# A change to a kernel

A Trainium2 kernel in raw Bass. Each change is traced through the code before it is run; then its result is given, and at the end why.

## The inputs

From the reference program:

~~~python
kernel_name = 'mk_decoder_postln_d1_seqx_r4_a7bde1'
~~~

The reference program's inputs, by name, type and shape:

~~~text
x: float32 [16, 100, 256]
ctx_1024: float32 [16, 361, 256]
L0_attn_Wq: float32 [256, 256]
L0_attn_bq: float32 [256]
L0_attn_Wk: float32 [256, 256]
L0_attn_bk: float32 [256]
L0_attn_Wv: float32 [256, 256]
L0_attn_bv: float32 [256]
L0_attn_Wo: float32 [256, 256]
L0_attn_bo: float32 [256]
L0_attn_Wd: float32 [64, 64]
L0_attn_bd: float32 [64]
L0_attn_Wg: float32 [64, 256]
L0_attn_bg: float32 [64]
L0_attn_Wgp: float32 [256, 64]
L0_attn_bgp: float32 [256]
L0_xattn_Wq: float32 [256, 256]
L0_xattn_bq: float32 [256]
L0_xattn_Wkv: float32 [256, 512]
L0_xattn_bkv: float32 [512]
L0_xattn_Wout: float32 [256, 256]
L0_xattn_bout: float32 [256]
L0_ffn_W_r: float32 [256, 256]
L0_ffn_W_k: float32 [256, 256]
L0_ffn_W_v: float32 [256, 256]
L0_ffn_mu_r: float32 [256]
L0_ffn_mu_k: float32 [256]
~~~

## The kernel

This version passes the check below. Parts that the changes do not touch are left out, as marked.

~~~python
import concourse.bass as bass
from concourse import mybir
from contextlib import ExitStack
F32 = mybir.dt.float32
F32R = mybir.dt.float32r
ACT = mybir.ActivationFunctionType
ALU = mybir.AluOpType
AX = mybir.AxisListType
B, S, D, SC = 16, 100, 256, 361
P = 128
C = D // P
SCP = SC + 1
H1, DH1 = 8, 32
HC1 = P // DH1
TOPK = max(int(S * 0.1), 1)
GATE = H1 * H1
H2, DH2 = 16, 16
NG = H2 // 2
KC = [(0, 128), (128, 128), (256, SC - 256)]
VW = 32
STACK = 3 * C
EPS = 1e-5
SCALE1 = float(DH1) ** -0.5
SCALE2 = float(DH2) ** -0.5
QSW = NG * 2 * S + 56
UNITS = 6
NPT = 3
SLOTS = 6
W_NAMES = ["q1", "k1", "v1", "o1", "q2", "k2", "v2", "o2", "r", "k", "v"]
VEC = {n: i for i, n in enumerate(
    ["bq1_0", "bq1_1", "bk1_0", "bk1_1", "bq2_0", "bq2_1", "bk2_0", "bk2_1",
     "mur_0", "mur_1", "muk_0", "muk_1", "bgp_0", "bgp_1", "bd", "bg"])}
NVEC = len(VEC)
ROWS = ["bv1", "bo1", "bv2", "bo2"]
def decoder_layer(nc, x, xT, ctxT, wpack, vecs, rows, wd, wg, wgp, consts, out):
    es = ExitStack()
    with es:
        def sb(name, shape, dt=F32):
            return es.enter_context(nc.sbuf_tensor(name, shape, dt))
        def sem(name):
            return es.enter_context(nc.semaphore(name))
        def two(make, name, *a):
            return [make(f"{name}{i}", *a) for i in range(2)]
        bank = [es.enter_context(nc.psum_tensor(f"bank{i}", [P, 512], F32)) for i in range(8)]
        w = sb("w", [P, len(W_NAMES), C, D])
        W = {n: w[:, i] for i, n in enumerate(W_NAMES)}
# ... lines 47 to 57 left out
        ROW = {n: rowb[:, i] for i, n in enumerate(ROWS)}
        mhalf = sb("mhalf", [P, 1])
        wkh, wkl, wvh, wvl = (sb(n, [P, C, D], F32R) for n in ("wkh", "wkl", "wvh", "wvl"))
        def v(name):
            return vec[:, VEC[name]:VEC[name] + 1]
# ... lines 63 to 83 left out
        p1 = two(sb, "p1", [S, H1, S])
        den1 = sb("den1", [S, H1])
        rden1 = two(sb, "rden1", [S, H1])
# ... lines 87 to 155 left out
        e1_ok, p1_ok, rden1_ok, pn_ok = (sem(n) for n in ("e1_ok", "p1_ok", "rden1_ok", "pn_ok"))
        pT_ps, pT_sb = sem("pT_ps"), sem("pT_sb")
        aT_ps, aT_sb = sem("aT_ps"), sem("aT_sb")
        d_ps, dmix_ok, mix_ok = sem("d_ps"), sem("dmix_ok"), sem("mix_ok")
        y1_ps, xbo_ok = sem("y1_ps"), sem("xbo_ok")
        ln1, ve1, rstd1 = sem("ln1"), sem("ve1"), sem("rstd1")
        x1T_ps, x1T_sb = sem("x1T_ps"), sem("x1T_sb")
# ... lines 163 to 189 left out
        N_W = 7
        def carry(eng):
            eng.sem_inc(carried, 1)
        block = es.enter_context(nc.Block())
        @block.sync
        def _(sp):
# ... lines 196 to 203 left out
            def load_x(b, par, reused):
                if reused:
                    sp.wait_ge(xbo_ok, b - 1)
                    carry(sp)
                sp.dma_start(xin[par][:], x[bass.ds(b, 1)].rearrange("a s d -> (a s) d")).then_inc(x_in[par], 16)
# ... lines 209 to 215 left out
            def stack_k(b, par, free):
                if free:
                    sp.wait_ge(pv_ok, 2 * UNITS * (b - 1))
                    carry(sp)
                for c in range(C):
                    sp.wait_ge(kl_ok, C * b + c + 1)
                    carry(sp)
                    for copy, src in enumerate((kh, kh, kl)):
                        sp.dma_start(ks[par][32 * copy:32 * copy + 32, 4 * c:4 * c + 4, :].bitcast(F32),
                                     src[:, c, :].bitcast(F32)).then_inc(ks_in[par], 16)
            def stack_q(b, par, free):
                if free:
                    sp.wait_ge(pv_ok, 2 * UNITS * (b - 1))
                    carry(sp)
                sp.wait_ge(ql_ok, b + 1)
                carry(sp)
                qv = qst[par][:, 0:NG * 2 * S].bitcast(F32).rearrange("p (c j q) -> p c j q", c=C, j=4)
                for c in range(C):
                    for copy, src in enumerate((qh, ql, qh)):
                        sp.dma_start(qv[32 * copy:32 * copy + 32, c],
                                     src[:, c].bitcast(F32).rearrange("p t q -> p (t q)")).then_inc(qs_in[par], 16)
            def max_row(b, par, half):
                sp.wait_ge(mrow_ok, 2 * b + half + 1)
                carry(sp)
                sp.dma_start(qst[par][96:97, half * 8 * S:(half + 1) * 8 * S].bitcast(F32)
                             .rearrange("p (h q) -> p h q", h=8), mrow[half][:].bitcast(F32)).then_inc(m_in[half], 16)
            def store(b, par):
                sp.wait_ge(ln3, 4 * (b + 1))
                carry(sp)
                sp.dma_start(out[bass.ds(b, 1)].rearrange("a s d -> (a s) d"), x3[par][:]).then_inc(out_done[par], 16)
            def load_ctx(b, par):
                sp.wait_ge(ctxl_ok, b - 1)
                carry(sp)
                sp.dma_start(ctxf[par][:], ctxT[bass.ds(b, 1)].rearrange("a p c s -> (a p) c s")
                             ).then_inc(ctx_in[par], 16)
            def window(b, par, prev2=True, nxt=True, nxt3=True):
                reused = not (isinstance(b, int) and b == 0)
                max_row(b, par, 0)
                if nxt:
                    stack_k(b + 1, 1 - par, reused)
                if prev2:
                    store(b - 2, par)
                if nxt:
                    stack_q(b + 1, 1 - par, reused)
                max_row(b, par, 1)
                if nxt3:
                    load_ctx(b + 3, 1 - par)
# ... lines 263 to 267 left out
            window(1, 1, prev2=False)
            with sp.Fori(0, (B - 6) // 2) as i:
                for k in range(2):
                    window(2 * i + 2 + k, k)
            window(B - 4, 0)
            window(B - 3, 1, nxt3=False)
            window(B - 2, 0, nxt3=False)
            window(B - 1, 1, nxt=False, nxt3=False)
            store(B - 2, 0)
            store(B - 1, 1)
# ... lines 278 to 280 left out
        def _(pool):
            pool.memset(ones_row[:], 1.0).then_inc(ones_ok, 1)
            pool.memset(mhalf[:], -0.5)
            def fetch_x(b, par, first):
                if first:
                    pool.wait_ge(xT_in, 16)
                else:
                    pool.wait_ge(v_ps, b - 1)
                pool.tensor_copy(xTb[par][:], xT_all[:, :, bass.ds(b * S, S)]).then_inc(xTb_ok, 1)
            def prepare_x(b, par, first):
                pool.wait_ge(x_in[par], 16 * (b // 2) + 16 if isinstance(b, int) else 8 * (b - par) + 16)
                if not first:
                    pool.wait_ge(ln1, 4 * (b - 2) + 1)
                pool.wait_ge(rows_ok, 2)
                pool.tensor_tensor(xbo[par][:], xin[par][:], ROW["bo1"][0:S], ALU.add).then_inc(xbo_ok, 1)
                if not first:
                    pool.wait_ge(mix_ok, b - 1)
                pool.wait_ge(gate_ok, C)
                pool.tensor_copy(gb[par][:], gate_all[:, :, bass.ds(b, 1)].rearrange("p c a -> p (c a)")
                                 ).then_inc(gb_ok, 1)
            def spread_keys(b, first):
                pool.wait_ge(qk_sb, 2 * C * (b + 1))
                if not first:
                    pool.wait_ge(s_ps, b)
                for c in range(C):
                    last = pool.tensor_tensor(kbd[:, c], kt[:, c:c + 1, :].broadcast_to([P, HC1, S]),
                                              quad_mask.rearrange("p (j a) -> p j a", a=1).broadcast_to([P, HC1, S]),
                                              ALU.mult)
                last.then_inc(kbd_ok, 1)
            def inv_std(n, ln, at, ve_s, rstd_s):
                pool.wait_ge(ln, at)
                carry(pool)
                pool.tensor_scalar(ve[:], mv[:, 1:2], EPS, None, ALU.add).then_inc(ve_s, 1)
                pool.wait_ge(ve_s, n + 1)
                pool.tensor_tensor(rstd[:], ve[:], mhalf[0:S], ALU.pow).then_inc(rstd_s, 1)
            def normalise(b, par):
                pool.wait_ge(rden1_ok, b + 1)
                pool.tensor_tensor(p1[par][:], p1[par][:],
                                   rden1[par][:].rearrange("p (h a) -> p h a", a=1).broadcast_to([S, H1, S]),
                                   ALU.mult).then_inc(pn_ok, 1)
            def s_window(b, par, prev=True, nxt=True):
                if nxt:
                    spread_keys(b + 1, False)
                if prev:
                    inv_std(b - 1, ln1, 4 * (b - 1) + 3, ve1, rstd1)
                normalise(b, par)
                if nxt:
                    prepare_x(b + 1, 1 - par, isinstance(b, int) and b == 0)
            fetch_x(0, 0, True)
            fetch_x(1, 1, True)
            prepare_x(0, 0, True)
            spread_keys(0, True)
            def s_full(b, par):
                s_window(b, par)
                fetch_x(b + 2, par, False)
            s_window(0, 0, prev=False)
            fetch_x(2, 0, False)
            with pool.Fori(0, (B - 4) // 2) as i:
                for k in range(2):
                    s_full(2 * i + 1 + k, (1 + k) % 2)
            s_full(B - 3, 1)
            s_window(B - 2, 0)
            s_window(B - 1, 1, nxt=False)
            inv_std(B - 1, ln1, 4 * (B - 1) + 3, ve1, rstd1)
            def ctx_low(b, par, first):
                pool.wait_ge(ctxh_ok, b + 1)
                pool.tensor_tensor(ctxl[:], ctxf[par][:], ctxh[:].bitcast(F32), ALU.subtract).then_inc(ctxl_ok, 1)
            def q_split(b, first):
                pool.wait_ge(qf_ok, b + 1)
                if not first:
                    pool.wait_ge(ql_ok, b)
                    pool.wait_ge(qh_ok, b)
                for c in range(C):
                    last = pool.tensor_tensor(qm[:, c], qf[:, c:c + 1, :].broadcast_to([P, 2, S]),
                                              pair_mask.rearrange("p (t a) -> p t a", a=1).broadcast_to([P, 2, S]),
                                              ALU.mult)
                last.then_inc(qm_ok, 1)
                pool.wait_ge(qm_ok, b + 1)
                pool.wait_ge(qh_ok, b + 1)
                pool.tensor_tensor(ql[:], qm[:], qh[:].bitcast(F32), ALU.subtract).then_inc(ql_ok, 1)
            def residual2(b, first):
                if not first:
                    pool.wait_ge(ln2, 4 * (b - 1) + 1)
                pool.tensor_tensor(xres[:], x1_all[:, bass.ds(b * D, D)], ROW["bo2"][0:S], ALU.add
                                   ).then_inc(xres_ok, 1)
            def x_window(b, par, prev=True, prev2=True, nxt=True, nxt2=True):
                if prev2:
                    n = b - 2
                    pool.wait_ge(x2T_ok, n + 1)
                    pool.wait_ge(xrk_ok, n) if not (isinstance(b, int) and b == 2) else None
                    pool.tensor_tensor(dx[:], x2T[:, :, 1:1 + S], x2T[:, :, 0:S], ALU.subtract).then_inc(dx_ok, 1)
                    pool.wait_ge(kr_ok, n + 1)
                    pool.tensor_tensor(ka[:], kr[:], kr[:], ALU.mult).then_inc(ka_ok, 1)
                    inv_std(n, ln3, 4 * n + 3, ve3, rstd3)
                if nxt:
                    q_split(b + 1, False)
                if prev:
                    residual2(b - 1, isinstance(b, int) and b == 1)
                    inv_std(b - 1, ln2, 4 * (b - 1) + 3, ve2, rstd2)
                if nxt2:
                    ctx_low(b + 2, par, False)
            def x_tail(n):
                pool.wait_ge(x2T_ok, n + 1)
                pool.wait_ge(xrk_ok, n)
                pool.tensor_tensor(dx[:], x2T[:, :, 1:1 + S], x2T[:, :, 0:S], ALU.subtract).then_inc(dx_ok, 1)
                pool.wait_ge(kr_ok, n + 1)
                pool.tensor_tensor(ka[:], kr[:], kr[:], ALU.mult).then_inc(ka_ok, 1)
                inv_std(n, ln3, 4 * n + 3, ve3, rstd3)
            pool.wait_ge(ln1, 4 * B)
            ctx_low(0, 0, True)
            q_split(0, True)
# ... lines 392 to 406 left out
        def _(act):
# ... lines 408 to 417 left out
            for c in range(C):
                act.activation(gate_all[:, c], bank[3][:, c * B:(c + 1) * B], ACT.Identity, bias=v(f"bgp_{c}")
                               ).then_inc(gate_ok, 1)
            def evac_qk(b, first):
                act.wait_ge(qk_ps, b + 1)
                if not first:
                    act.wait_ge(s_ps, b)
                    act.wait_ge(kbd_ok, b)
                for n, (dst, name) in enumerate(((qs, "bq1"), (kt, "bk1"))):
                    for c in range(C):
                        k = (n * C + c) * S
                        act.activation(dst[:, c], b_qk[:, k:k + S], ACT.Identity, bias=v(f"{name}_{c}")
                                       ).then_inc(qk_sb, 1)
            def evac_scores(b, par, first):
                for c in range(C):
                    act.wait_ge(s_ps, b + 1)
                    if not first:
                        act.wait_ge(p1_ok, b - 1)
                    act.activation(s_sb[par][:, HC1 * c:HC1 * c + HC1].rearrange("p h k -> p (h k)"),
                                   b_s[c][0:S, 0:HC1 * S], ACT.Copy).then_inc(s_ok, 1)
            def exps1(b, par, heads, first):
                act.wait_ge(negm_ok, b + 1)
                if not first:
                    act.wait_ge(p1_ok, b)
                for h in heads:
                    act.activation(e1[:, h], s_sb[par][:, h], ACT.Exp, bias=negm1[:, h:h + 1], scale=SCALE1
                                   ).then_inc(e1_ok, 1)
            def evac_pT(b, k, first):
                act.wait_ge(pT_ps, 2 * b + k + 1)
                if not first:
                    act.wait_ge(aT_ps, b)
                act.activation(pT1[:, HC1 * k:HC1 * k + HC1].rearrange("p h k -> p (h k)"),
                               b_pT[0:S, 0:HC1 * S], ACT.Copy).then_inc(pT_sb, 1)
            def evac_aT(b, first):
                act.wait_ge(aT_ps, b + 1)
                if not first:
                    act.wait_ge(mix_ok, b)
                act.activation(aT[:].rearrange("p c q -> p (c q)"), b_aT[:, 0:C * S], ACT.Copy).then_inc(aT_sb, 1)
            def evac_x1T(b):
                act.wait_ge(x1T_ps, b + 1)
                act.activation(x1T_all[:, :, bass.ds(b * S, S)], b_aT[:, 0:C * S].rearrange("p (c q) -> p c q", c=C),
                               ACT.Copy).then_inc(x1T_sb, 1)
            def s_window(b, par, prev=True, prev_first=False, nxt=True, first=False):
                if prev:
                    evac_pT(b - 1, 0, prev_first)
                    evac_pT(b - 1, 1, prev_first)
                exps1(b, par, range(H1), first)
                if nxt:
                    evac_qk(b + 1, False)
                if prev:
                    evac_aT(b - 1, prev_first)
                if nxt:
                    evac_scores(b + 1, 1 - par, isinstance(b, int) and b == 0)
                if prev:
                    evac_x1T(b - 1)
            evac_qk(0, True)
            evac_scores(0, 0, True)
            s_window(0, 0, prev=False, first=True)
            s_window(1, 1, prev_first=True)
            with act.Fori(0, (B - 4) // 2) as i:
                for k in range(2):
                    s_window(2 * i + 2 + k, k)
            s_window(B - 2, 0)
            s_window(B - 1, 1, nxt=False)
            evac_pT(B - 1, 0, False)
            evac_pT(B - 1, 1, False)
            evac_aT(B - 1, False)
            evac_x1T(B - 1)
            def k_high(b, par_prev, c, first):
                act.wait_ge(k_ps, C * b + c + 1)
                if not first and c == 0:
                    act.wait_ge(ks_in[par_prev], 16 * STACK * stacked(b - 1))
                act.activation(kh[:, c], b_m[c][:, 0:SCP], ACT.Identity, bias=v(f"bk2_{c}")).then_inc(kh_ok, 1)
            def stacked(b):
                return b // 2 + 1 if isinstance(b, int) else b // 2 + 1
            def q_full(b, first):
                act.wait_ge(q_ps, b + 1)
                if not first:
                    act.wait_ge(qm_ok, b)
                for c in range(C):
                    last = act.activation(qf[:, c], b_m[1][:, c * S:(c + 1) * S], ACT.Identity, bias=v(f"bq2_{c}"))
                last.then_inc(qf_ok, 1)
            def exp2(b, u, no_slot_wait=False):
                n = 2 * UNITS * b + u
                rows_n = KC[u % 3][1]
                act.wait_ge(t_ps, n + 1)
                if not no_slot_wait:
                    act.wait_ge(pv_ok, n - SLOTS + 1)
                act.activation(pe2[0:rows_n, u % SLOTS],
                               b_t[u % NPT][0:rows_n].rearrange("p (g q) -> p g q", g=2)[:, :, 0:2 * S],
                               ACT.Exp, scale=SCALE2).then_inc(exp_ok, 1)
            def neg_max(b, half, first):
                act.wait_ge(mT_ps, 2 * b + half + 1)
                if not first:
                    act.wait_ge(m_in[half], 16 * b)
                act.activation(mrow[half][:], b_m[0][0:8, 0:S], ACT.Copy, scale=-1.0).then_inc(mrow_ok, 1)
            def out_T(b, first):
                act.wait_ge(pv_ok, 2 * UNITS * (b + 1))
                if not first:
                    act.wait_ge(ot_ps, b)
                act.activation(oT[:].rearrange("p h q -> p (h q)"), b_o[:, 0:4 * S], ACT.Copy).then_inc(oT_ok, 1)
            def att_T(b, first):
                act.wait_ge(at_ps, b + 1)
                if not first:
                    act.wait_ge(y2_ps, b)
                act.activation(attT[:].rearrange("p c q -> p (c q)"), b_m[0][:, 0:C * S], ACT.Copy).then_inc(attT_ok, 1)
            def ffn_T(n, first):
                act.wait_ge(x2T_ps, n + 1)
                if first:
                    act.wait_ge(zeroed, 1)
                else:
                    act.wait_ge(xrk_ok, n)
                act.activation(x2T[:, :, 1:1 + S], b_m[0][:, 0:C * S].rearrange("p (c q) -> p c q", c=C),
                               ACT.Copy).then_inc(x2T_ok, 1)
            def ffn_rk(n, first):
                act.wait_ge(r_ps, n + 1)
                if not first:
                    act.wait_ge(sg_ok, n)
                act.activation(th[:], b_m[1][0:S, 0:D], ACT.Tanh, scale=0.5).then_inc(th_ok, 1)
                act.wait_ge(kf_ps, n + 1)
                if not first:
                    act.wait_ge(ka_ok, n)
                act.activation(kr[:].rearrange("p c q -> p (c q)"), b_m[0][:, 0:C * S], ACT.Relu).then_inc(kr_ok, 1)
            def x_window(b, par, prev=True, prev2=True, nxt=True):
                small = isinstance(b, int)
                if nxt:
# ... lines 544 to 574 left out
            x_window(3, 1)
            with act.Fori(0, (B - 6) // 2) as i:
                for k in range(2):
                    x_window(2 * i + 4 + k, k)
# ... lines 579 to 589 left out
        def _(pe):
# ... lines 591 to 605 left out
            pe.wait_ge(gate_ok, C)
            def project(b, par, first):
                if not first:
                    pe.wait_ge(qk_sb, 2 * C * b)
                pe.wait_ge(xTb_ok, b + 1)
                for n, name in enumerate(("q1", "k1")):
                    for c in range(C):
                        o = b_qk[:, (n * C + c) * S:(n * C + c + 1) * S]
                        for i in range(C):
                            last = pe.matmul(o, W[name][:, i, c * P:(c + 1) * P], xTb[par][:, i],
                                             start=(i == 0), stop=(i == C - 1))
                last.then_inc(qk_ps, 1)
                if not first:
                    pe.wait_ge(v_sb, b)
                for i in range(C):
                    last = pe.matmul(b_v[0:S, 0:D], xTb[par][:, i], W["v1"][:, i], start=(i == 0), stop=(i == C - 1))
                last.then_inc(v_ps, 1)
            def scores(b, par, first):
                pe.wait_ge(qk_sb, 2 * C * (b + 1))
                pe.wait_ge(kbd_ok, b + 1)
                if not first:
                    pe.wait_ge(s_ok, 2 * b)
                for c in range(C):
                    last = pe.matmul(b_s[c][0:S, 0:HC1 * S], qs[:, c], kbd[:, c].rearrange("p h k -> p (h k)"),
                                     start=True, stop=True)
                last.then_inc(s_ps, 1)
            def turn_probs(b, par, k, first):
                pe.wait_ge(pn_ok, b + 1)
                if not first:
                    pe.wait_ge(pT_sb, 2 * b + k)
                for h in range(HC1 * k, HC1 * k + HC1):
                    last = pe.transpose(b_pT[0:S, (h % HC1) * S:(h % HC1 + 1) * S], p1[par][:, h], ident[0:S, 0:S])
                last.then_inc(pT_ps, 1)
            def mix_values(b, par, first):
                pe.wait_ge(pT_sb, 2 * b + 2)
                pe.wait_ge(v_sb, b + 1)
                if not first:
                    pe.wait_ge(x1T_sb, b)
                for h in range(H1):
                    j, c = h % HC1, h // HC1
                    last = pe.matmul(b_aT[DH1 * j:DH1 * (j + 1), c * S:(c + 1) * S],
                                     v1[par][:, DH1 * h:DH1 * (h + 1)], pT1[:, h], start=True, stop=True)
                last.then_inc(aT_ps, 1)
            def distil(b, first):
                pe.wait_ge(aT_sb, b + 1)
                if not first:
                    pe.wait_ge(dmix_ok, b)
                pe.matmul(b_d[:, 0:C * S], wd_sb[:], aT[:].rearrange("p c q -> p (c q)"), start=True, stop=True
                          ).then_inc(d_ps, 1)
            def out1(b, first):
                pe.wait_ge(mix_ok, b + 1)
                if not first:
                    pe.wait_ge(ln1, 4 * (b - 1) + 1)
                for c in range(C):
                    last = pe.matmul(b_y[0:S, 0:D], mixT[:, c], W["o1"][:, c], start=(c == 0), stop=(c == C - 1))
                last.then_inc(y1_ps, 1)
            def turn_x1(b):
                pe.wait_ge(ln1, 4 * (b + 1))
                for c in range(C):
                    last = pe.transpose(b_aT[:, c * S:(c + 1) * S], x1b[:, c * P:(c + 1) * P], ident[0:S, 0:S])
                last.then_inc(x1T_ps, 1)
            def s_window(b, par, prev=True, prev_first=False, nxt=True):
                q = 1 - par
                if prev:
                    turn_probs(b - 1, q, 0, prev_first)
                if nxt:
                    project(b + 1, q, False)
                if prev:
                    turn_probs(b - 1, q, 1, False)
                    mix_values(b - 1, q, prev_first)
                if nxt:
                    scores(b + 1, q, False)
                if prev:
                    distil(b - 1, prev_first)
                    out1(b - 1, prev_first)
                    turn_x1(b - 1)
            project(0, 0, True)
            scores(0, 0, True)
            s_window(0, 0, prev=False)
            s_window(1, 1, prev_first=True)
            with pe.Fori(0, (B - 4) // 2) as i:
                for k in range(2):
                    s_window(2 * i + 2 + k, k)
            s_window(B - 2, 0)
            s_window(B - 1, 1, nxt=False)
            turn_probs(B - 1, 1, 0, False)
            turn_probs(B - 1, 1, 1, False)
            mix_values(B - 1, 1, False)
            distil(B - 1, False)
            out1(B - 1, False)
            turn_x1(B - 1)
            def split_product(o, pairs):
                todo = [(a, m) for wh, wl, xh, xl in pairs for a, m in ((wh, xh), (wh, xl), (wl, xh))]
                for n, (a, m) in enumerate(todo):
                    last = pe.matmul(o, a, m, start=(n == 0), stop=(n == len(todo) - 1))
                return last
            def proj_k(b, c, wait):
                if c == 0:
                    pe.wait_ge(ctxl_ok, b + 1)
                for s_, n_ in wait:
                    pe.wait_ge(s_, n_)
                co = slice(c * P, (c + 1) * P)
                split_product(b_m[c][:, 0:SCP], [(wkh[:, i, co], wkl[:, i, co], ctxh[:, i], ctxl[:, i])
                                                 for i in range(C)]).then_inc(k_ps, 1)
            def proj_v(b, part, wait):
                for s_, n_ in wait:
                    pe.wait_ge(s_, n_)
                for kc in ((0, 1), (2,))[part]:
                    k0, n = KC[kc]
                    o = b_m[part][0:n, (kc % 2) * D:(kc % 2 + 1) * D]
                    last = split_product(o, [(ctxh[:, i, k0:k0 + n], ctxl[:, i, k0:k0 + n], wvh[:, i], wvl[:, i])
                                             for i in range(C)])
                last.then_inc(v2_ps, 1)
            def head_max(b, par, h, first=False):
                n = H2 * b + h
                if h == 0:
                    pe.wait_ge(ks_in[par], 16 * STACK * (b // 2 + 1))
                    pe.wait_ge(qs_in[par], 16 * STACK * (b // 2 + 1))
                if not (first and h < 2):
                    pe.wait_ge(max_ok, n - 1)
                pe.matmul(b_max[h % 2][0:S, 0:SCP], qst[par][0:96, h * S:(h + 1) * S], ks[par][0:96, h // 2, :],
                          start=True, stop=True).then_inc(max_ps, 1)
            def turn_max(b, par, half, wait):
                pe.wait_ge(max_ok, H2 * b + 8 * half + 8)
                for s_, n_ in wait:
                    pe.wait_ge(s_, n_)
                pe.transpose(b_m[0][0:8, 0:S], m2[par][:, 8 * half:8 * half + 8], ident[0:S, 0:S]).then_inc(mT_ps, 1)
            def t_unit(b, par, u, first=False):
                n = 2 * UNITS * b + u
                gp, (k0, kn) = u // 3, KC[u % 3]
                if u % UNITS == 0:
                    pe.wait_ge(m_in[u // UNITS], 16 * (b + 1))
                if not (first and u < NPT):
                    pe.wait_ge(exp_ok, n - NPT + 1)
                for i in range(2):
                    g = 2 * gp + i
                    last = pe.matmul(b_t[u % NPT][0:kn, i * D:(i + 1) * D], ks[par][:, g, k0:k0 + kn],
                                     qst[par][:, g * 2 * S:g * 2 * S + D], start=True, stop=True)
                last.then_inc(t_ps, 1)
# ... lines 745 to 758 left out
            def proj_q(b, wait):
                for s_, n_ in wait:
                    pe.wait_ge(s_, n_)
                for c in range(C):
                    for i in range(C):
                        last = pe.matmul(b_m[1][:, c * S:(c + 1) * S], W["q2"][:, i, c * P:(c + 1) * P],
                                         x1T_all[:, i, bass.ds(b * S, S)], start=(i == 0), stop=(i == C - 1))
                last.then_inc(q_ps, 1)
            def turn_out(b, wait):
                pe.wait_ge(oT_ok, b + 1)
                for s_, n_ in wait:
                    pe.wait_ge(s_, n_)
                for k in range(4):
                    last = pe.transpose(b_m[0][0:S, k * P:(k + 1) * P], oT[:, k], ident)
                last.then_inc(ot_ps, 1)
            def turn_att(b):
                pe.wait_ge(att_ok, b + 1)
                av = att[:].rearrange("p h d -> p (h d)")
                for c in range(C):
                    last = pe.transpose(b_m[0][:, c * S:(c + 1) * S], av[:, c * P:(c + 1) * P], ident[0:S, 0:S])
                last.then_inc(at_ps, 1)
            def out2(b, wait):
                pe.wait_ge(attT_ok, b + 1)
                for s_, n_ in wait:
                    pe.wait_ge(s_, n_)
                for c in range(C):
                    last = pe.matmul(b_m[1][0:S, 0:D], attT[:, c], W["o2"][:, c], start=(c == 0), stop=(c == C - 1))
                last.then_inc(y2_ps, 1)
            def turn_x2(n, wait):
                pe.wait_ge(ln2, 4 * (n + 1))
                for s_, n_ in wait:
                    pe.wait_ge(s_, n_)
                for c in range(C):
                    last = pe.transpose(b_m[0][:, c * S:(c + 1) * S], x2[:, c * P:(c + 1) * P], ident[0:S, 0:S])
                last.then_inc(x2T_ps, 1)
            def ffn_in(n, wait):
                pe.wait_ge(xrk_ok, n + 1)
                for s_, n_ in wait:
                    pe.wait_ge(s_, n_)
                for i in range(C):
                    last = pe.matmul(b_m[1][0:S, 0:D], xr[:, i], W["r"][:, i], start=(i == 0), stop=(i == C - 1))
                last.then_inc(r_ps, 1)
                for c in range(C):
                    for i in range(C):
                        last = pe.matmul(b_m[0][:, c * S:(c + 1) * S], W["k"][:, i, c * P:(c + 1) * P], xk[:, i],
                                         start=(i == 0), stop=(i == C - 1))
                last.then_inc(kf_ps, 1)
            def ffn_out(n):
                pe.wait_ge(ka_ok, n + 1)
                pe.wait_ge(th_ok, n + 1)
                for i in range(C):
                    last = pe.matmul(b_m[1][0:S, 0:D], ka[:, i], W["v"][:, i], start=(i == 0), stop=(i == C - 1))
                last.then_inc(f_ps, 1)
            def x_window(b, par, prev=True, prev2=True, nxt=True):
                first = isinstance(b, int) and b == 0
                pfirst = isinstance(b, int) and b == 1
# ... lines 815 to 883 left out
                turn_max(b, par, 1, [(attT_ok, b)] if prev else [(mrow_ok, 2 * b + 1)])
            pe.wait_ge(x1T_sb, B)
            pe.wait_ge(wsplit, 4)
            pe.wait_ge(zeroed, 2)
            pe.wait_ge(ln1, 4 * B)
            proj_k(0, 0, [])
            proj_k(0, 1, [])
# ... lines 891 to 918 left out
        def _(dve):
# ... lines 920 to 932 left out
            dve.wait_ge(gate_t, 1)
            dve.tensor_scalar(g1s[:], g1[:], 0.5, 0.5, ALU.mult, ALU.add).then_inc(gate_u, 1)
            dve.wait_ge(rows_ok, 2)
            dve.wait_ge(zeroed, 2)
            def values(b, par):
                dve.wait_ge(v_ps, b + 1)
                if not (isinstance(b, int) and b < 2):
                    dve.wait_ge(aT_ps, b - 1)
                dve.tensor_tensor(v1[par][:], b_v[0:S, 0:D], ROW["bv1"][0:S], ALU.add).then_inc(v_sb, 1)
            def distilled(b, par):
                dve.wait_ge(d_ps, b + 1)
                dve.scalar_tensor_tensor(dmix[:].rearrange("p c q -> p (c q)"), b_d[:, 0:C * S], v("bd"),
                                         aT[:].rearrange("p c q -> p (c q)"), ALU.add, ALU.subtract
                                         ).then_inc(dmix_ok, 1)
                dve.wait_ge(dmix_ok, b + 1)
                dve.wait_ge(gb_ok, b + 1)
                if not (isinstance(b, int) and b == 0):
                    dve.wait_ge(y1_ps, b)
                for c in range(C):
                    last = dve.scalar_tensor_tensor(mixT[:, c], dmix[:, c], gb[par][:, c:c + 1], aT[:, c],
                                                    ALU.mult, ALU.add)
                last.then_inc(mix_ok, 1)
            def stats(n, ln, y):
                dve.wait_ge(ln, 4 * n + 1)
                dve.bn_stats(st[:], y[:]).then_inc(ln, 1)
                dve.wait_ge(ln, 4 * n + 2)
                carry(dve)
                dve.bn_aggr(mv[:], st[:]).then_inc(ln, 1)
            def norm(n, ln, rstd_s, y, dst):
                dve.wait_ge(ln, 4 * n + 3)
                dve.wait_ge(rstd_s, n + 1)
                return dve.tensor_scalar(dst, y[:], mv[:, 0:1], rstd[:], ALU.subtract, ALU.mult)
            def residual1(b, par):
                dve.wait_ge(y1_ps, b + 1)
                dve.wait_ge(xbo_ok, b + 1)
                dve.tensor_tensor(y1[:], b_y[0:S, 0:D], xbo[par][:], ALU.add).then_inc(ln1, 1)
                stats(b, ln1, y1)
            def norm1(b):
                if not (isinstance(b, int) and b == 0):
                    dve.wait_ge(x1T_ps, b)
                norm(b, ln1, rstd1, y1, x1b[:])
                norm(b, ln1, rstd1, y1, x1_all[:, bass.ds(b * D, D)]).then_inc(ln1, 1)
            def s_window(b, par, prev=True, nxt=True):
                first = isinstance(b, int) and b == 0
                q = 1 - par
                dve.wait_ge(s_ok, 2 * b + 2)
                carry(dve)
                for h in range(H1):
                    last = dve.max(top1[:, h], s_sb[par][:, h])
                last.then_inc(top1_ok, 1)
                dve.wait_ge(top1_ok, b + 1)
                if not first:
                    dve.wait_ge(e1_ok, H1 * b)
                dve.tensor_scalar(negm1[:], top1[:, :, 0], -SCALE1, None, ALU.mult).then_inc(negm_ok, 1)
                for h in range(H1):
                    last = dve.match_replace(rest[:, h], top1[:, h], s_sb[par][:, h], -3.0e38)
                last.then_inc(rest_ok, 1)
                dve.wait_ge(rest_ok, b + 1)
                carry(dve)
                for h in range(H1):
                    last = dve.max(top2[:, h], rest[:, h])
                last.then_inc(top2_ok, 1)
                if prev:
                    distilled(b - 1, q)
                if nxt:
                    values(b + 1, q)
                dve.wait_ge(top2_ok, b + 1)
                dve.wait_ge(e1_ok, H1 * (b + 1))
                if not (isinstance(b, int) and b < 2):
                    dve.wait_ge(pT_ps, 2 * (b - 1))
                for h in range(H1):
                    last = dve.scalar_tensor_tensor(p1[par][:, h], s_sb[par][:, h],
                                                    top2[:, h, TOPK - 9:TOPK - 8], e1[:, h],
                                                    ALU.is_ge, ALU.mult, accum_out=den1[:, h:h + 1])
                    if prev and h == 3:
                        residual1(b - 1, q)
                last.then_inc(p1_ok, 1)
                dve.wait_ge(p1_ok, b + 1)
                dve.reciprocal(rden1[par][:], den1[:]).then_inc(rden1_ok, 1)
                if prev:
                    norm1(b - 1)
            values(0, 0)
            s_window(0, 0, prev=False)
            s_window(1, 1)
            with dve.Fori(0, (B - 4) // 2) as i:
                for k in range(2):
                    s_window(2 * i + 2 + k, k)
            s_window(B - 2, 0)
            dve.wait_ge(w_in, 16 * N_W)
            for hi, src in ((wkh, W["k2"]), (wvh, W["v2"])):
                dve.tensor_copy(hi[:], src).then_inc(wsplit, 1)
            dve.wait_ge(wsplit, 2)
            for hi, lo, src in ((wkh, wkl, W["k2"]), (wvh, wvl, W["v2"])):
                dve.tensor_tensor(lo[:], src, hi[:].bitcast(F32), ALU.subtract).then_inc(wsplit, 1)
            s_window(B - 1, 1, nxt=False)
            distilled(B - 1, 1)
            residual1(B - 1, 1)
            norm1(B - 1)
            def ctx_high(b, par, reuse):
                dve.wait_ge(ctx_in[par], 16 * (b // 2 + 1))
                if reuse:
                    dve.wait_ge(v2_ps, 2 * b)
                dve.tensor_copy(ctxh[:], ctxf[par][:]).then_inc(ctxh_ok, 1)
            def k_low(b, c):
                dve.wait_ge(kh_ok, C * b + c + 1)
                dve.scalar_tensor_tensor(kl[:, c], b_m[c][:, 0:SCP], v(f"bk2_{c}"), kh[:, c].bitcast(F32),
                                         ALU.add, ALU.subtract).then_inc(kl_ok, 1)
            def values2(b, par, part, reuse):
                dve.wait_ge(v2_ps, 2 * b + part + 1)
                if reuse:
                    dve.wait_ge(pv_ok, 2 * UNITS * (b - 1))
                for kc in ((0, 1), (2,))[part]:
                    n = KC[kc][1]
                    dve.tensor_tensor(vx[par][0:n, kc, :, 0:DH2],
                                      b_m[part][0:n, (kc % 2) * D:(kc % 2 + 1) * D].rearrange("p (h d) -> p h d", d=DH2),
                                      ROW["bv2"][0:n].rearrange("p (h d) -> p h d", d=DH2), ALU.add
                                      ).then_inc(v2_sb, 1)
            def q_high(b, par_prev, first):
                dve.wait_ge(qm_ok, b + 1)
                if not first:
                    dve.wait_ge(qs_in[par_prev], 16 * STACK * ((b - 1) // 2 + 1))
                dve.tensor_copy(qh[:], qm[:]).then_inc(qh_ok, 1)
            def head_max(b, par, h, first):
                n = H2 * b + h
                dve.wait_ge(max_ps, n + 1)
                if h == 0 and not first:
                    dve.wait_ge(mT_ps, 2 * (b - 1))
                dve.tensor_reduce(m2[par][:, h:h + 1], b_max[h % 2][0:S, 0:SC], AX.X, ALU.max).then_inc(max_ok, 1)
            def attention(b):
                dve.wait_ge(ot_ps, b + 1)
                ov = b_m[0][0:S, :].rearrange("p (h e) -> p h e", e=VW)
                dve.reciprocal(rden2[:], ov[:, :, DH2]).then_inc(rden2_ok, 1)
                dve.wait_ge(rden2_ok, b + 1)
                if not (isinstance(b, int) and b == 0):
                    dve.wait_ge(at_ps, b)
                dve.tensor_tensor(att[:], ov[:, :, 0:DH2],
                                  rden2[:].rearrange("p (h a) -> p h a", a=1).broadcast_to([S, H2, DH2]),
                                  ALU.mult).then_inc(att_ok, 1)
            def residual2(b):
                dve.wait_ge(y2_ps, b + 1)
                dve.wait_ge(xres_ok, b + 1)
                dve.tensor_tensor(y2[:], b_m[1][0:S, 0:D], xres[:], ALU.add).then_inc(ln2, 1)
                stats(b, ln2, y2)
            def norm2(b):
                if not (isinstance(b, int) and b == 0):
                    dve.wait_ge(x2T_ps, b)
                norm(b, ln2, rstd2, y2, x2[:]).then_inc(ln2, 1)
            def shift_mix(n):
                dve.wait_ge(dx_ok, n + 1)
                if not (isinstance(n, int) and n == 0):
                    dve.wait_ge(kf_ps, n)
                for c in range(C):
                    dve.scalar_tensor_tensor(xr[:, c], dx[:, c], v(f"mur_{c}"), x2T[:, c, 0:S], ALU.mult, ALU.add)
                    last = dve.scalar_tensor_tensor(xk[:, c], dx[:, c], v(f"muk_{c}"), x2T[:, c, 0:S],
                                                    ALU.mult, ALU.add)
                last.then_inc(xrk_ok, 1)
            def sigmoid_r(n):
                dve.wait_ge(th_ok, n + 1)
                dve.tensor_scalar(sg[:], th[:], 0.5, 0.5, ALU.mult, ALU.add).then_inc(sg_ok, 1)
            def residual3(n):
                dve.wait_ge(f_ps, n + 1)
                dve.wait_ge(sg_ok, n + 1)
                dve.tensor_tensor(rv[:], b_m[1][0:S, 0:D], sg[:], ALU.mult).then_inc(rv_ok, 1)
                dve.wait_ge(rv_ok, n + 1)
                dve.tensor_tensor(y3[:], rv[:], x2[:], ALU.add).then_inc(ln3, 1)
                stats(n, ln3, y3)
            def norm3(n, par):
                if not (isinstance(n, int) and n < 2):
                    dve.wait_ge(out_done[par], 16 * (n // 2))
                norm(n, ln3, rstd3, y3, x3[par][:]).then_inc(ln3, 1)
            def x_window(b, par, prev=True, prev2=True, nxt=True, nxt2=True):
                small = isinstance(b, int)
                fm = small and b < 2
# ... lines 1106 to 1174 left out
def kernel(**inputs):
# ... lines 1176 to 1179 left out
    def chunks(m):
        return m.reshape(C, P, -1).transpose(1, 0, 2)
# ... lines 1182 to 1209 left out
    args = [nc.dram_tensor(k, m.shape, mybir.dt.from_np(m.dtype), kind="ExternalInput").ap()
            for k, m in arrays.items()]
    out = nc.dram_tensor("out_0", (B, S, D), F32, kind="ExternalOutput").ap()
# ... lines 1213 to 1216 left out
~~~

## The check

Each version is built for the chip and then run in the instruction-level simulator with its race detector on. The run must end, and the outputs must be finite and agree with the reference within bounds. A version can fail by a data race, a semaphore race, a deadlock, NaN or inf, wrong values, a read of memory that it has not written, or a refusal by the build. The simulator fills memory that was never written with NaN and refuses most reads of bytes that still belong to an earlier tile.

## Change 1, to the kernel above

~~~diff
--- before.py
+++ after.py
@@ -315,32 +315,37 @@
                 pool.tensor_tensor(rstd[:], ve[:], mhalf[0:S], ALU.pow).then_inc(rstd_s, 1)
             def normalise(b, par):
                 pool.wait_ge(rden1_ok, b + 1)
-                pool.tensor_tensor(p1[par][:], p1[par][:],
-                                   rden1[par][:].rearrange("p (h a) -> p h a", a=1).broadcast_to([S, H1, S]),
-                                   ALU.mult).then_inc(pn_ok, 1)
-            def s_window(b, par, prev=True, nxt=True):
-                if nxt:
-                    spread_keys(b + 1, False)
-                if prev:
-                    inv_std(b - 1, ln1, 4 * (b - 1) + 3, ve1, rstd1)
-                normalise(b, par)
-                if nxt:
-                    prepare_x(b + 1, 1 - par, isinstance(b, int) and b == 0)
+                for k in range(2):
+                    hs = slice(HC1 * k, HC1 * (k + 1))
+                    pool.tensor_tensor(p1[par][:, hs], p1[par][:, hs],
+                                       rden1[par][:, hs].rearrange("p (h a) -> p h a", a=1).broadcast_to([S, HC1, S]),
+                                       ALU.mult).then_inc(pn_ok, 1)
+            def s_window(b, par, prev=True, prev2=True, nxt2=True, nxt3=True):
+                if prev:
+                    normalise(b - 1, 1 - par)
+                if prev2:
+                    inv_std(b - 2, ln1, 4 * (b - 2) + 3, ve1, rstd1)
+                prepare_x(b, par, isinstance(b, int) and b < 2)
+                if nxt2:
+                    spread_keys(b + 2, False)
+                if nxt3:
+                    fetch_x(b + 3, 1 - par, False)
             fetch_x(0, 0, True)
             fetch_x(1, 1, True)
-            prepare_x(0, 0, True)
             spread_keys(0, True)
-            def s_full(b, par):
-                s_window(b, par)
-                fetch_x(b + 2, par, False)
-            s_window(0, 0, prev=False)
             fetch_x(2, 0, False)
-            with pool.Fori(0, (B - 4) // 2) as i:
+            spread_keys(1, False)
+            s_window(0, 0, prev=False, prev2=False)
+            s_window(1, 1, prev2=False)
+            with pool.Fori(0, (B - 6) // 2) as i:
                 for k in range(2):
-                    s_full(2 * i + 1 + k, (1 + k) % 2)
-            s_full(B - 3, 1)
-            s_window(B - 2, 0)
-            s_window(B - 1, 1, nxt=False)
+                    s_window(2 * i + 2 + k, k)
+            s_window(B - 4, 0)
+            s_window(B - 3, 1, nxt3=False)
+            s_window(B - 2, 0, nxt2=False, nxt3=False)
+            s_window(B - 1, 1, nxt2=False, nxt3=False)
+            normalise(B - 1, 1)
+            inv_std(B - 2, ln1, 4 * (B - 2) + 3, ve1, rstd1)
             inv_std(B - 1, ln1, 4 * (B - 1) + 3, ve1, rstd1)
             def ctx_low(b, par, first):
                 pool.wait_ge(ctxh_ok, b + 1)
@@ -457,31 +462,36 @@
                 act.wait_ge(x1T_ps, b + 1)
                 act.activation(x1T_all[:, :, bass.ds(b * S, S)], b_aT[:, 0:C * S].rearrange("p (c q) -> p c q", c=C),
                                ACT.Copy).then_inc(x1T_sb, 1)
-            def s_window(b, par, prev=True, prev_first=False, nxt=True, first=False):
+            def s_window(b, par, prev=True, prev2=True, nxt=True, nxt2=True):
+                first, prev_first = (isinstance(b, int) and b == n for n in range(2))
+                if nxt:
+                    evac_scores(b + 1, 1 - par, first)
                 if prev:
                     evac_pT(b - 1, 0, prev_first)
+                exps1(b, par, range(0, HC1), first)
+                if prev:
                     evac_pT(b - 1, 1, prev_first)
-                exps1(b, par, range(H1), first)
-                if nxt:
-                    evac_qk(b + 1, False)
+                exps1(b, par, range(HC1, H1), first)
                 if prev:
                     evac_aT(b - 1, prev_first)
-                if nxt:
-                    evac_scores(b + 1, 1 - par, isinstance(b, int) and b == 0)
-                if prev:
-                    evac_x1T(b - 1)
+                if nxt2:
+                    evac_qk(b + 2, False)
+                if prev2:
+                    evac_x1T(b - 2)
             evac_qk(0, True)
             evac_scores(0, 0, True)
-            s_window(0, 0, prev=False, first=True)
-            s_window(1, 1, prev_first=True)
+            evac_qk(1, False)
+            s_window(0, 0, prev=False, prev2=False)
+            s_window(1, 1, prev2=False)
             with act.Fori(0, (B - 4) // 2) as i:
                 for k in range(2):
                     s_window(2 * i + 2 + k, k)
-            s_window(B - 2, 0)
-            s_window(B - 1, 1, nxt=False)
+            s_window(B - 2, 0, nxt2=False)
+            s_window(B - 1, 1, nxt=False, nxt2=False)
             evac_pT(B - 1, 0, False)
             evac_pT(B - 1, 1, False)
             evac_aT(B - 1, False)
+            evac_x1T(B - 2)
             evac_x1T(B - 1)
             def k_high(b, par_prev, c, first):
                 act.wait_ge(k_ps, C * b + c + 1)
@@ -620,7 +630,7 @@
                 for i in range(C):
                     last = pe.matmul(b_v[0:S, 0:D], xTb[par][:, i], W["v1"][:, i], start=(i == 0), stop=(i == C - 1))
                 last.then_inc(v_ps, 1)
-            def scores(b, par, first):
+            def scores(b, first):
                 pe.wait_ge(qk_sb, 2 * C * (b + 1))
                 pe.wait_ge(kbd_ok, b + 1)
                 if not first:
@@ -630,17 +640,17 @@
                                      start=True, stop=True)
                 last.then_inc(s_ps, 1)
             def turn_probs(b, par, k, first):
-                pe.wait_ge(pn_ok, b + 1)
+                pe.wait_ge(pn_ok, 2 * b + k + 1)
                 if not first:
                     pe.wait_ge(pT_sb, 2 * b + k)
                 for h in range(HC1 * k, HC1 * k + HC1):
                     last = pe.transpose(b_pT[0:S, (h % HC1) * S:(h % HC1 + 1) * S], p1[par][:, h], ident[0:S, 0:S])
                 last.then_inc(pT_ps, 1)
-            def mix_values(b, par, first):
+            def mix_values(b, par):
                 pe.wait_ge(pT_sb, 2 * b + 2)
                 pe.wait_ge(v_sb, b + 1)
-                if not first:
-                    pe.wait_ge(x1T_sb, b)
+                if not (isinstance(b, int) and b < 2):
+                    pe.wait_ge(x1T_sb, b - 1)
                 for h in range(H1):
                     j, c = h % HC1, h // HC1
                     last = pe.matmul(b_aT[DH1 * j:DH1 * (j + 1), c * S:(c + 1) * S],
@@ -659,41 +669,45 @@
                 for c in range(C):
                     last = pe.matmul(b_y[0:S, 0:D], mixT[:, c], W["o1"][:, c], start=(c == 0), stop=(c == C - 1))
                 last.then_inc(y1_ps, 1)
-            def turn_x1(b):
+            def turn_x1(b, at):
                 pe.wait_ge(ln1, 4 * (b + 1))
+                pe.wait_ge(aT_sb, at)
                 for c in range(C):
                     last = pe.transpose(b_aT[:, c * S:(c + 1) * S], x1b[:, c * P:(c + 1) * P], ident[0:S, 0:S])
                 last.then_inc(x1T_ps, 1)
-            def s_window(b, par, prev=True, prev_first=False, nxt=True):
+            def s_window(b, par, prev=True, prev2=True, nxt=True, nxt2=True):
                 q = 1 - par
+                prev_first = isinstance(b, int) and b == 1
+                if nxt:
+                    scores(b + 1, False)
                 if prev:
                     turn_probs(b - 1, q, 0, prev_first)
-                if nxt:
-                    project(b + 1, q, False)
-                if prev:
                     turn_probs(b - 1, q, 1, False)
-                    mix_values(b - 1, q, prev_first)
-                if nxt:
-                    scores(b + 1, q, False)
-                if prev:
+                    mix_values(b - 1, q)
                     distil(b - 1, prev_first)
+                if nxt2:
+                    project(b + 2, par, False)
+                if prev:
                     out1(b - 1, prev_first)
-                    turn_x1(b - 1)
+                if prev2:
+                    turn_x1(b - 2, b)
             project(0, 0, True)
-            scores(0, 0, True)
-            s_window(0, 0, prev=False)
-            s_window(1, 1, prev_first=True)
+            scores(0, True)
+            project(1, 1, False)
+            s_window(0, 0, prev=False, prev2=False)
+            s_window(1, 1, prev2=False)
             with pe.Fori(0, (B - 4) // 2) as i:
                 for k in range(2):
                     s_window(2 * i + 2 + k, k)
-            s_window(B - 2, 0)
-            s_window(B - 1, 1, nxt=False)
+            s_window(B - 2, 0, nxt2=False)
+            s_window(B - 1, 1, nxt=False, nxt2=False)
             turn_probs(B - 1, 1, 0, False)
             turn_probs(B - 1, 1, 1, False)
-            mix_values(B - 1, 1, False)
+            mix_values(B - 1, 1)
             distil(B - 1, False)
             out1(B - 1, False)
-            turn_x1(B - 1)
+            turn_x1(B - 2, B)
+            turn_x1(B - 1, B)
             def split_product(o, pairs):
                 todo = [(a, m) for wh, wl, xh, xl in pairs for a, m in ((wh, xh), (wh, xl), (wl, xh))]
                 for n, (a, m) in enumerate(todo):
@@ -972,7 +986,7 @@
                     dve.wait_ge(x1T_ps, b)
                 norm(b, ln1, rstd1, y1, x1b[:])
                 norm(b, ln1, rstd1, y1, x1_all[:, bass.ds(b * D, D)]).then_inc(ln1, 1)
-            def s_window(b, par, prev=True, nxt=True):
+            def s_window(b, par, prev=True, prev2=True, nxt=True):
                 first = isinstance(b, int) and b == 0
                 q = 1 - par
                 dve.wait_ge(s_ok, 2 * b + 2)
@@ -992,6 +1006,8 @@
                 for h in range(H1):
                     last = dve.max(top2[:, h], rest[:, h])
                 last.then_inc(top2_ok, 1)
+                if prev2:
+                    norm1(b - 2)
                 if prev:
                     distilled(b - 1, q)
                 if nxt:
@@ -1004,16 +1020,14 @@
                     last = dve.scalar_tensor_tensor(p1[par][:, h], s_sb[par][:, h],
                                                     top2[:, h, TOPK - 9:TOPK - 8], e1[:, h],
                                                     ALU.is_ge, ALU.mult, accum_out=den1[:, h:h + 1])
-                    if prev and h == 3:
-                        residual1(b - 1, q)
                 last.then_inc(p1_ok, 1)
                 dve.wait_ge(p1_ok, b + 1)
                 dve.reciprocal(rden1[par][:], den1[:]).then_inc(rden1_ok, 1)
                 if prev:
-                    norm1(b - 1)
+                    residual1(b - 1, q)
             values(0, 0)
-            s_window(0, 0, prev=False)
-            s_window(1, 1)
+            s_window(0, 0, prev=False, prev2=False)
+            s_window(1, 1, prev2=False)
             with dve.Fori(0, (B - 4) // 2) as i:
                 for k in range(2):
                     s_window(2 * i + 2 + k, k)
@@ -1025,6 +1039,7 @@
             for hi, lo, src in ((wkh, wkl, W["k2"]), (wvh, wvl, W["v2"])):
                 dve.tensor_tensor(lo[:], src, hi[:].bitcast(F32), ALU.subtract).then_inc(wsplit, 1)
             s_window(B - 1, 1, nxt=False)
+            norm1(B - 2)
             distilled(B - 1, 1)
             residual1(B - 1, 1)
             norm1(B - 1)
~~~

### Trace

1. Hunks in order.
- Pool `normalise`: split into two head halves, `pn_ok` rises by 2 per block; touches `p1`, `rden1`.
- Pool `s_window` and driver: `normalise(b-1)`, `inv_std(b-2)`, `prepare_x(b)`, `spread_keys(b+2)`, `fetch_x(b+3)`, new prologue and tail.
- ACT `s_window` and driver: `evac_scores(b+1)` first, exps in halves, `evac_qk(b+2)`, `evac_x1T(b-2)`, tail with two `evac_x1T`.
- PE `scores`: `par` dropped. `turn_probs`: `pn_ok` threshold `2*b+k+1`. `mix_values`: `x1T_sb` wait is now `b-1`. `turn_x1`: new wait on `aT_sb`. New window order and tail; bank `b_aT`.
- DVE: `norm1(b-2)` moves before `distilled(b-1)`, `residual1(b-1)` moves after the reciprocal; tail gains `norm1(B-2)`. Touches `y1`, `mv`, `rstd`, `x1b`, `ln1`.

2. Does the split `pn_ok` count match? Block b gives increments 2b+1 for heads 0-3 and 2b+2 for heads 4-7. `turn_probs(b, par, k)` waits `2 * b + k + 1` and reads `range(HC1 * k, HC1 * k + HC1)`. Block 0 needs 1 then 2; block 7 needs 15 then 16; block 15 needs 31 then 32. Each half reads exactly what was counted. The operands are fp32 SBUF tensors of shape [100, 4, 100], the same kind as before.

3. Prologue, by hand. PE runs `project(0)`, `scores(0)` and `project(1)`, which needs `qk_sb` 4, `xTb_ok` 2 and `v_sb` 1. Pool runs fetch 0, fetch 1, keys 0, then `fetch_x(2)` on `v_ps` 1, then `spread_keys(1)` on `qk_sb` 8 and `s_ps` 1. ACT runs `evac_qk(0)`, `evac_scores(0)`, then `evac_qk(1)` on `qk_ps` 2, `s_ps` 1, `kbd_ok` 1. None of these waits on a later item of its own queue, and the prologue runs through.

4. Window 0. `scores(1)` needs `qk_sb` 8, `kbd_ok` 2, `s_ok` 2, all from the prologue. `project(2)` needs `v_sb` 2 from `values(1)` in DVE window 0, which needs `v_ps` 2. ACT `evac_qk(2)` follows `exps1(0)`, fed by `negm_ok` 1. Pool `prepare_x(0)` and `spread_keys(2)` on `qk_sb` 12 follow. No cycle.

5. Middle window, b = 6: is there a circular wait? DVE `norm1(4)` needs `rstd1` 5 from Pool `inv_std(4)`, which follows `normalise(5)` on `rden1_ok` 6, produced in DVE window 5. DVE `distilled(5)` needs `d_ps` 6, hence `evac_aT(5)`, hence `exps1(6)`, whose `negm_ok` 7 precedes it on DVE. `project(8)` needs `v_sb` 8 from `values(7)`, placed before the p1 work. `residual1(5)` needs `out1(5)`, after that project. `turn_x1(4)` needs `ln1` 20 from `norm1(4)`, and `aT_sb` 6. All dependences point backwards.

6. Reuse of small buffers. `y1` and `mv` of block b-1 are written after `norm1(b-2)` has read them: same queue order alone does not prove completion, but `stats` and `residual1` come after `distilled(b-1)`, several intervening instructions and waits. `rstd` is rewritten by `inv_std(n)` only after `ln1` 4n+3, which lies beyond the 4n of the preceding `norm1`. `xbo[par]` is protected by `ln1 >= 4*(b-2)+1`, `gb[par]` by `mix_ok >= b-1`; both are skipped only for b < 2, on fresh buffers. `xTb`: `fetch_x(b+3)` waits for `v_ps` b+2, the end of `project(b+1)`.

7. `s_sb[1-par]` is refilled earlier now. `evac_scores(b+1)` still waits `p1_ok >= b`, so DVE has finished block b-1, whose p1 needed all `e1_ok` of that block. The `qs`/`kt` reuse by `evac_qk(b+2)` waits `s_ps` and `kbd_ok` b+2. Closed by those lines.

8. Pool trip counts: windows 0, 1, then 2..11, then 12, 13, 14, 15. Fetches reach 15 from window 12, keys reach 15 from window 13. `inv_std(14)` and `inv_std(15)` are in the tail. Every block is covered once.

9. Bank `b_aT`, steady state. Two writers share it: `mix_values(w-1)` and `turn_x1(w-2)` in window w. `turn_x1(w-2, w)` waits `aT_sb >= w`, so the mix result is drained. The next `mix_values(w)` waits `x1T_sb >= w-1`, so `evac_x1T(w-2)` is done. `mix_values(1)` waits only for `x1T_sb` 0, but `distil(0)` ahead of it waited `aT_sb` 1. The alternation holds while a mix separates two turns.

10. Bank `b_aT`, tail. With B = 16, PE issues `mix_values(15)` (on `x1T_sb` 14), `distil(15)`, `out1(15)`, `turn_x1(14, 16)`, `turn_x1(15, 16)`. No mix lies between the last two turns. The second waits only `pe.wait_ge(ln1, 4 * (b + 1))` = 64 and `pe.wait_ge(aT_sb, at)` = 16. ACT must read the first result: `evac_x1T(14)` waits `x1T_ps` 15, reads `b_aT[:, 0:C * S]`, increments `x1T_sb` to 15. Does either PE wait imply that read?

11. `aT_sb` 16 comes from `evac_aT(15)`, issued on ACT before `evac_x1T(14)`, so it says nothing of it. `ln1` 64 comes from DVE `norm1(15)`, which waits `dve.wait_ge(x1T_ps, b)` = 15, `ln1` 63 and `rstd1` 16. `x1T_ps` 15 is PE's own increment, the very one that releases ACT; `rstd1` 16 is Pool's, from `ln1` 63. No `x1T_sb` value enters this chain. In the earlier order, `mix_values(15)` waited `x1T_sb >= 15` before `turn_x1(15)`; here that threshold is 14.

12. So PE's transposes into columns 0:200 of the bank and ACT's read of the same columns are unordered. The two norm instructions on DVE may let ACT finish first in time, but no semaphore states it. The Trainium skill's PSUM page says that TensorE writing and ScalarE reading one bank and quadrant together is a collision, and asks for a semaphore guard by bank.

13. Weighing. Prologue, windows and counts hold, so no hang is expected first, and timing probably leaves values intact. The one fault found is the missing order between `evac_x1T(14)` and `turn_x1(15, 16)` on `b_aT`, absent on every schedule and visible to a race detector. Left-out lines hold neither of these two functions' waits. The forecast is a data race.

Verdict before the run: it fails with a data race (chance of passing: 5 in 100).

### Result

The version failed with a data race.

~~~text
PsumBankConflict: PSUM bank conflict (core 0): PE WRITE(bank5) and the earlier Activation READ(bank5) both use PSUM bank 5, partitions 0-31, and nothing orders them: the earlier instruction is Activation instruction #293 and engine PE is only synchronized with Activation instructions through #292.
Prior Instruction I-1170 : ACT Activation wait:S[x1T_ps]>=15 out=[dt.float32@xT_all_set+1400:[[3200, 128], [1600, 2], [1, 100]]] in=[dt.float32@bank5_set:[[512, 128], [1, 200]], 0, 1, 0] func=ActivationFunctionType.Copy  update:S[x1T_sb]++1
Current Instruction I-2196 :  PE Matmult wait:S[aT_sb]>=16 out=[dt.float32@bank5_set:[[512, 128], [1, 100]]] in=[dt.float32@cst_set:[[134, 100], [1, 100]], dt.float32@x1b_set:[[256, 100], [1, 128]]] start_tensor_calc=True stop_tensor_calc=True is_transpose=True tile_size=(128, 128) tile_position=(0, 0) 
~~~

## Trying a fix

Steps 10 to 12 found it. The message's bank5 is `b_aT`: Activation #293 is `evac_x1T(14)`, waiting `x1T_ps` 15, and the PE transpose waiting `aT_sb` 16 is `turn_x1(15, 16)`. PE's knowledge stops at #292; it needs `x1T_sb` 15. Only this tail places two turns with no mix between.

~~~diff
--- before.py
+++ after.py
@@ -708,4 +708,5 @@
             out1(B - 1, False)
             turn_x1(B - 2, B)
+            pe.wait_ge(x1T_sb, B - 1)
             turn_x1(B - 1, B)
             def split_product(o, pairs):
~~~

`evac_x1T(14)` raises `x1T_sb` to 15 only after its read, so the second transpose now follows it. That read needs `x1T_ps` 15, given by the earlier `turn_x1(14, 16)`, and earlier ACT items need nothing from the waiting transpose, so no cycle forms. The final increment to 16 comes after this wait. Steady-state turns stay guarded by `mix_values`. The remaining risk is a hidden conflict in the reordered windows or in left-out bank sharing; the printed waits show none. Chance of passing: 90 in 100.

The patched version passed the check.

The pass confirms that one wait on `x1T_sb` 15 removes the conflict and that the tail still drains. The patch cures the fault and adds no more order than needed: the second turn's PSUM write must follow ACT's read, so only an unsafe overlap is given up. No printed line calls for the same mend. The patched version was not run on a chip, and the reordered windows passed only together, so no hunk is proven alone.

## Why change 1 failed

The rule is the Trainium skill's on PSUM: two engines that use one bank and quadrant need a semaphore between them, and it must stand for completion of the earlier access.

In the kernel before the change, `mix_values(15)` waited for `x1T_sb` 15 ahead of the only tail turn, and each turn's `ln1` wait followed its own mix.

A chip lacks this order too. An overlap would be a PSUM collision with wrong reads, or block 14's `x1T_all` would take block 15's data; how often timing hides it is not known.

The trace in hindsight. The forecast was right. Steps 10 and 11 decided it, and both hold. The pass with one added wait also supports the closings in steps 3 to 9, on counts, prologue and buffer reuse, for the simulator only. Step 6's reason for `y1` and `mv`, "several intervening instructions and waits", was thin, though the check raised no objection to the patched version.

To carry over. When a software pipeline gains a stage, walk the drained tail separately: two writers of one PSUM bank that alternate in the steady state may run back to back there, and the second needs a wait that implies, directly or through other waits, the completion of the read between them; the increment that released the reader does not imply it.
